# A change to a kernel

A Trainium2 kernel in raw Bass. Each change is traced through the code before it is run; then its result is given, and at the end why.

## The inputs

From the reference program:

~~~python
kernel_name = 'mk_conv_seq_d2_conv_nchw64_r2_2a6a9c'
~~~

The reference program's inputs, by name, type and shape:

~~~text
x: float32 [8, 32, 128, 128]
L0_conv_conv_w: float32 [72, 32]
L0_conv_bn_gamma: float32 [72]
L0_conv_bn_beta: float32 [72]
L0_conv_bn_mean: float32 [72]
L0_conv_bn_var: float32 [72]
L0_conv_lamb_l: float32 [32]
L0_conv_lamb_h: float32 [32]
L0_conv_inside_all: float32 [32, 1, 1]
L1_conv_w1: float32 [32, 32, 20, 20]
~~~

## The kernel

This version passes the check below. Parts that the changes do not touch are left out, as marked.

~~~python
from contextlib import ExitStack
import numpy as np
import concourse.bass as bass
from concourse import mybir
N, C, H = 8, 32, 128
MODES = 20
GROUPS, TAPS = 8, 9
J, Q, S = 4, 3, 2
SQ = S * Q
NP = SQ * 2 * J + 2 * J
NU = 2 * MODES + 4
NEDGE = 2 * (S * MODES + 1)
NDATA = SQ * NU + 2 * NEDGE
KT = TAPS + 1
KROWS = KT * J
PLANE = SQ * MODES
ND, NA, NB = 2 * PLANE, 3 * SQ * 8, 4 * PLANE
NTERM = 9
HALF = 33
NW = 2 * HALF
NF = 21 * 2
TRIPLES = 11
BPAD = 32
REACH = 4
CPAD = C + 2 * REACH
WSHARES = N - 2
WSTEP = S * Q * MODES // WSHARES
O_LT = 0
O_ID = 64
O_RU = O_ID + 128
O_RE = O_RU + S * 2 * NU
O_BAS = O_RE + NEDGE
O_BT = O_BAS + 3 * PLANE
O_TW = O_BT + N * N
O_LH = O_TW + NW
NC128 = O_LH + 3 * H
O_TAB = 0
O_MA = ND + NA + NB
O_MB, O_MC = O_MA + H, O_MA + 2 * H
O_PICK = O_MA + 3 * H
NC40 = O_PICK + GROUPS * TAPS
P_L, P_H, P_IN = 0, C, 2 * C
P_GAMMA = 3 * C
P_BETA, P_MEAN, P_VAR = P_GAMMA + GROUPS, P_GAMMA + 2 * GROUPS, P_GAMMA + 3 * GROUPS
NPAR = P_GAMMA + 4 * GROUPS
def frequency(s, j, q):
    a = min(Q * j + q, MODES // 2)
    return a if s == 0 else (MODES - a) % MODES
def column(s, b):
    return b if s == 0 else (MODES - b) % MODES
def gaussian():
    k = np.exp(-0.5 * np.arange(-REACH, REACH + 1, dtype=np.float32) ** 2)
    return (k / k.sum()).astype(np.float64)
def blur_matrix(n):
    k = gaussian()
    m = np.zeros((n, n))
    for o in range(n):
        for i in range(2 * REACH + 1):
            m[o, min(max(o + i - REACH, 0), n - 1)] += k[i]
    return m
def constants():
# ... lines 62 to 149 left out
    narrow[:, O_PICK:] = np.tile(t[:, None] == np.arange(TAPS)[None], (1, GROUPS))
    return wide, narrow
def hartley_conv_kernel(nc, x, wide, narrow, params, conv_wt, mix_w, out):
    fp32 = mybir.dt.float32
    ALU = mybir.AluOpType
    ACT = mybir.ActivationFunctionType
    AX = mybir.AxisListType
    HC = C // 2
    G1 = 8
    NG1 = C // G1
    def view(ap, *dims):
        return bass.AP(tensor=ap.tensor, offset=ap.offset, ap=[ap.ap[0], *[list(d) for d in dims]])
    def from_(n, least):
        return not isinstance(n, int) or n >= least
    ctx = ExitStack()
    with ctx:
        def sb(name, shape):
            return ctx.enter_context(nc.sbuf_tensor(name, shape, fp32))
        def sem(name):
            return ctx.enter_context(nc.semaphore(name))
# ... lines 170 to 175 left out
        w_raw = sb("w_raw", [128, S * Q * MODES, CPAD])
# ... lines 177 to 183 left out
        bn = sb("bn", [KROWS, 2, GROUPS])
# ... lines 185 to 202 left out
        mixin = sb("mixin", [128, Q * MODES, J, 3, N])
        mixed = sb("mixed", [Q * C, N, S * J, BPAD])
        modes = sb("modes", [128, 2, C + 1, NF])
        cols = sb("cols", [3 * NF, 2, TRIPLES, NW])
        rows = sb("rows", [H, 2, C, H])
        ps = ctx.enter_context(nc.psum_tensor("ps", [128, 8, 512], fp32))
        consts_in, params_in, narrow_in, rest_in, weights_in = map(
            sem, ("consts_in", "params_in", "narrow_in", "rest_in", "weights_in"))
        x_in = [sem(f"x_in{i}") for i in range(4)]
        x_first, idle_ready = sem("x_first"), sem("idle_ready")
        freq_out, turned_y = sem("freq_out"), sem("turned_y")
        s1_done, y_out, s2_first, s2_done, pool_done, data_out = map(
            sem, ("s1_done", "y_out", "s2_first", "s2_done", "pool_done", "data_out"))
        setup, root_done, lf_done, k_step, bn_done, tanh_done, kb_done = map(
            sem, ("setup", "root_done", "lf_done", "k_step", "bn_done", "tanh_done", "kb_done"))
        coef_done, coef_used, f_step, parts_done, spread_done, acc_done, last_share = map(
            sem, ("coef_done", "coef_used", "f_step", "parts_done", "spread_done", "acc_done", "last_share"))
        pairs_done, blur_step = map(sem, ("pairs_done", "blur_step"))
        zeroed, mixin_dve, mixin_act, mix_done, mixed_act, mixed_dve = map(
            sem, ("zeroed", "mixin_dve", "mixin_act", "mix_done", "mixed_act", "mixed_dve"))
        turned, modes_act, modes_dve, t_done, cols_act, cols_dve = map(
            sem, ("turned", "modes_act", "modes_dve", "t_done", "cols_act", "cols_dve"))
        f_done, rows_act, rows_dve = map(sem, ("f_done", "rows_act", "rows_dve"))
        out_done = [sem(f"out_done{i}") for i in range(2)]
        B_DATA, B_LF, B_COEF = 4, 5, 6
        B_T, B_F = 3, (5, 6, 7)
        K_LINKS, F_LINKS = 3, 5
        wide_row = k_wide[:, 0:1]
        def const(offset, *dims, rows_=128):
            return view(k_wide[0:rows_, offset:offset + 1], *dims)
        block = ctx.enter_context(nc.Block())
        CHUNKS = [(s, t, (6 if t == 0 else (5 if s < 2 else 4))) for t in (0, 6) for s in range(3)]
        FIRST = 18
        PLACED = (1, 3, 3, 4, 5, 5)
        ROUND = 5
        def data_at(sq):
            if sq == 0:
                return ps[:, B_LF, GROUPS * TAPS:GROUPS * TAPS + NU]
            return ps[:, B_DATA, sq * NU:(sq + 1) * NU]
        @block.sync
        def _(sp):
            by_row = x.rearrange("n c h w -> n h c w")
            def load_images(n, u, lo, hi):
                return sp.dma_start(view(x_ring[:, u, lo * H:lo * H + 1], (H, hi - lo), (1, H)),
                                    by_row[n, :, lo:hi, :])
            def load(n, u, half):
                if from_(n, 2):
                    sp.wait_ge(s1_done, (n - 2) * NG1 + (half + 1) * NG1 // 2)
                load_images(n, u, half * HC, (half + 1) * HC).then_inc(x_in[2 * u + half], 16)
            sp.dma_start(k_wide[:, 0:O_BAS], wide[:, 0:O_BAS]).then_inc(consts_in, 16)
            load_images(0, 0, 0, G1).then_inc(x_first, 16)
            load_images(0, 0, G1, HC).then_inc(x_in[0], 16)
            load(0, 0, 1)
            load(1, 1, 0)
            sp.dma_start(par[:, :], params).then_inc(params_in, 16)
            sp.dma_start(conv_sb[:, :], conv_wt).then_inc(params_in, 16)
            sp.dma_start(k_narrow[:, :], narrow).then_inc(narrow_in, 16)
            load(1, 1, 1)
            sp.dma_start(k_wide[:, O_BAS:], wide[:, O_BAS:]).then_inc(rest_in, 16)
            load(2, 0, 0)
            sp.dma_start(w_raw[:, :, :], mix_w).then_inc(weights_in, 16)
            load(2, 0, 1)
            for n in range(3, N):
                for half in range(2):
                    load(n, n % 2, half)
            def store(n, u):
                for lo, hi, placed in ((0, FIRST, PLACED[1]), (FIRST, C, ROUND)):
                    sp.wait_ge(rows_act, n * ROUND + placed)
                    sp.wait_ge(rows_dve, n * ROUND + placed)
                    dst = out[bass.ds(n, 1), lo:hi, :, :]
                    sp.dma_start(dst.rearrange("a c h w -> h (a c) w"), rows[:, u, lo:hi, :]
                                 ).then_inc(out_done[u], 16)
            with sp.Fori(0, N // 2) as it:
                for u in range(2):
                    store(it * 2 + u, u)
            for u in range(2):
                sp.wait_ge(out_done[u], 32 * (N // 2))
        @block.tensor
        def _(pe):
            def keep_busy(count):
                for _ in range(count):
                    nc.tensor.matmul(ps[:, 0, 0:256], idle[:, 0:128], idle[:, :], start=True, stop=True)
            def stage1(n, it, u, g):
                if isinstance(n, int) and n == 0 and g == 0:
                    pe.wait_ge(x_first, 16)
                elif g % 2 == 0 or (isinstance(n, int) and n == 0):
                    pe.wait_ge(x_in[2 * u + g // 2], it * 16 + 16)
                if from_(n, 1) or g >= 2:
                    pe.wait_ge(freq_out, n * NG1 + g - 1)
                for half in range(2):
                    at = (g * G1 + half * G1 // 2) * H
                    last = nc.tensor.matmul(ps[half * 64:half * 64 + 64, g % 2, :], const(O_LT, (1, 64)),
                                            x_ring[:, u, at:at + G1 // 2 * H], start=True, stop=True)
                last.then_inc(s1_done, 1)
            def turn_group(n, u, g):
                pe.wait_ge(freq_out, n * NG1 + g + 1)
                if from_(n, 1) or g >= 2:
                    pe.wait_ge(y_out, n * NG1 + g - 1)
                for i in range(G1 // 2):
                    last = nc.tensor.transpose(ps[:, 2 + g % 2, i * 128:(i + 1) * 128],
                                               freq[:, g % 2, i * H:(i + 1) * H], const(O_ID, (1, 128)))
                last.then_inc(turned_y, 1)
            def coefficients(m):
                pe.wait_ge(kb_done, m + 1)
                if from_(m, 1):
                    pe.wait_ge(coef_used, m)
                nc.tensor.matmul(ps[:, B_COEF, 0:ND + NA], kb[:, :], k_narrow[:, 0:ND + NA], start=True, stop=True)
                nc.tensor.matmul(ps[:, B_COEF + 1, 0:NB], kb[:, :], k_narrow[:, ND + NA:O_MA],
                                 start=True, stop=True).then_inc(coef_done, 1)
            def stage2(n, u, quarter):
                if quarter == 0:
                    pe.wait_ge(y_out, (n + 1) * NG1)
                    if from_(n, 1):
                        pe.wait_ge(data_out, n)
                if quarter < 3:
                    for sq in (2 * quarter, 2 * quarter + 1):
                        for cs in range(2):
                            last = nc.tensor.matmul(data_at(sq),
                                                    y_sb[:, u, (sq * 2 + cs) * J:(sq * 2 + cs + 1) * J, :],
                                                    const(O_RU + ((sq // Q) * 2 + cs) * NU, (1, NU)),
                                                    start=(cs == 0), stop=(cs == 1))
                        if sq == 0:
                            last.then_inc(s2_first, 1)
                else:
                    for r in range(2):
                        at = SQ * NU + r * NEDGE
                        last = nc.tensor.matmul(ps[:, B_DATA, at:at + NEDGE],
                                                y_sb[:, u, NP - 2 * J + r * J:NP - J + r * J, :],
                                                const(O_RE, (1, NEDGE)), start=True, stop=True)
                    last.then_inc(s2_done, 1)
            def filter_logits(n):
                if not from_(n, 1):
                    pe.wait_ge(params_in, 32)
                pe.wait_ge(pool_done, n + 1)
                if from_(n, 1):
                    pe.wait_ge(k_step, (n - 1) * K_LINKS + 1)
                nc.tensor.matmul(ps[0:KROWS, B_LF, 0:GROUPS * TAPS], view(pooled[:, 0:1], (0, KROWS)),
                                 conv_sb[:, :], start=True, stop=True).then_inc(lf_done, 1)
            def load_step(n, it, u):
                stage1(n, it, u, 0)
                stage2(n - 1, 1 - u, 0)
                stage1(n, it, u, 1)
                turn_group(n, u, 0)
                stage2(n - 1, 1 - u, 1)
                filter_logits(n - 1)
                stage1(n, it, u, 2)
                turn_group(n, u, 1)
                stage2(n - 1, 1 - u, 2)
                stage1(n, it, u, 3)
                turn_group(n, u, 2)
                stage2(n - 1, 1 - u, 3)
                coefficients(n - 1)
                turn_group(n, u, 3)
            pe.wait_ge(idle_ready, 1)
            keep_busy(3)
            pe.wait_ge(consts_in, 16)
            for g in range(NG1 + 1):
                if g < NG1:
                    stage1(0, 0, 0, g)
                if g > 0:
                    turn_group(0, 0, g - 1)
            load_step(1, 0, 1)
            with pe.Fori(1, N // 2) as it:
                for u in range(2):
                    load_step(it * 2 + u, it, u)
            stage2(N - 1, 1, 0)
            filter_logits(N - 1)
            for quarter in (1, 2, 3):
                stage2(N - 1, 1, quarter)
            coefficients(N - 1)
            keep_busy(8)
            pe.wait_ge(rest_in, 16)
            pe.wait_ge(parts_done, N)
            keep_busy(8)
            pe.wait_ge(blur_step, WSHARES * REACH)
            pe.wait_ge(mixin_dve, 1)
            pe.wait_ge(mixin_act, 1)
            for b in range(MODES):
                for q in range(Q):
# ... lines 382 to 387 left out
                if b % 8 == 7 or b == MODES - 1:
                    last.then_inc(mix_done, 1)
            def to_columns(n, u):
                pe.wait_ge(modes_act, n + 1)
                pe.wait_ge(modes_dve, n + 1)
                if from_(n, 1):
                    pe.wait_ge(cols_act, n)
                    pe.wait_ge(cols_dve, n)
                for t in range(TRIPLES):
                    last = nc.tensor.matmul(ps[0:3 * NF, B_T + t // 6, (t % 6) * NW:(t % 6 + 1) * NW],
                                            modes[:, u, 3 * t:3 * t + 3, :], const(O_TW, (1, NW)),
                                            start=True, stop=True)
                    if t in (5, TRIPLES - 1):
                        last.then_inc(t_done, 1)
            def to_rows(n, u):
                pe.wait_ge(cols_act, n + 1)
                pe.wait_ge(cols_dve, n + 1)
                for k, (s, t, nt) in enumerate(CHUNKS):
                    if k >= 3:
                        pe.wait_ge(rows_dve if k % 2 == 0 else rows_act, n * ROUND + PLACED[k - 3])
                    elif from_(n, 1):
                        pe.wait_ge(rows_dve if k % 2 == 0 else rows_act, (n - 1) * ROUND + PLACED[k + 3])
                    nc.tensor.matmul(ps[:, B_F[k % 3], 0:nt * NW],
                                     const(O_LH + s * H, (1, H), rows_=3 * NF), cols[:, u, t:t + nt, :],
                                     start=True, stop=True).then_inc(f_done, 1)
            pe.wait_ge(mixed_dve, 1)
            pe.wait_ge(mixed_act, 1)
            keep_busy(6)
            to_columns(0, 0)
            for n in (1, 2):
                to_columns(n, n % 2)
                to_rows(n - 1, (n - 1) % 2)
            with pe.Fori(1, 3) as it:
                for u in (1, 0):
                    n = it * 2 + (2 - u)
                    to_columns(n, u)
                    to_rows(n - 1, 1 - u)
            to_columns(N - 1, 1)
            to_rows(N - 2, 0)
            to_rows(N - 1, 1)
        def slot_view(n, part, sj, count):
            at = mixed_t[part, bass.ds(n, 1), sj * C:sj * C + 1]
            return view(at, (C, count), (1, C))
        def place_modes(copy, quadrants, n, u, sem_done):
            for quad in quadrants:
                cs, v = quad // 2, quad % 2
                part = slice(32 * quad, 32 * quad + 32)
                for q in range(Q):
                    rows_q = slice(q * C, q * C + C)
                    for s in range(S):
                        js = [j for j in range(J) if (Q * j + q <= MODES // 2 if s == 0
                                                      else 0 < Q * j + q < MODES // 2)]
                        c = Q * js[0] + q
                        at = 2 * ((c if s == 0 else MODES - c) + v) + cs
                        step = 2 * Q if s == 0 else -2 * Q
                        last = copy(view(modes[part, u, 0, at:at + 1], (step, len(js)), (NF, C)),
                                    slot_view(n, rows_q, s * J + js[0], len(js)))
            last.then_inc(sem_done, 1)
        def place_rows(copy, k, u):
            s, t, nt = CHUNKS[k]
            return copy(view(rows[:, u, 3 * t + s, 0:1], (3 * H, nt), (H - HALF, 2), (1, HALF)),
                        view(ps[:, B_F[k % 3], 0:1], (NW, nt), (HALF, 2), (1, HALF)))
        def unmix(copy, bank):
            b0, nb = bank * 8, min(8, MODES - bank * 8)
            copy(view(mixed[:, 0, 0, b0:b0 + 1], (BPAD, J), (S * J * BPAD, N), (1, nb)),
                 view(ps[0:Q * C, bank, 0:1], (2 * N, J), (1, N), (2 * J * N, nb)))
            skip = 0
            if bank == 0:
                skip = 1
                copy(view(mixed[:, 0, J, 0:1], (BPAD, J), (S * J * BPAD, N)),
                     view(ps[0:Q * C, 0, N:N + 1], (2 * N, J), (1, N)))
            first, at = MODES - b0 - skip, N + skip * 2 * J * N
            return copy(view(mixed[:, 0, J, first:first + 1], (BPAD, J), (S * J * BPAD, N), (-1, nb - skip)),
                        view(ps[0:Q * C, bank, at:at + 1], (2 * N, J), (1, N), (2 * J * N, nb - skip)))
        def place_parts(copy, j):
            part = slice(C * j, C * j + C)
            return copy(view(mixin[part, 0, j, 0, 0:1], (N, 2), (J * 3 * N, Q * MODES), (1, N)),
                        view(acc[part, 0, 0:1], (Q * MODES, 2), (1, Q * MODES), (PLANE, N)))
        def place_minus_odd(j):
            part = slice(C * j, C * j + C)
            return nc.scalar.mul(view(mixin[part, 0, j, 2, 0:1], (J * 3 * N, Q * MODES), (1, N)),
                                 view(acc[part, 0, 0:1], (1, Q * MODES), (PLANE, N)), -1.0)
        @block.scalar
        def _(act):
            act.wait_ge(setup, 1)
            nc.scalar.activation(bn[:, 0, :], bn[:, 1, :], ACT.Sqrt).then_inc(root_done, 1)
            def keep_freq(n, g):
                act.wait_ge(s1_done, n * NG1 + g + 1)
                nc.scalar.copy(freq[:, g % 2, :], ps[:, g % 2, :]).then_inc(freq_out, 1)
            def keep_y(n, u, g):
                act.wait_ge(turned_y, n * NG1 + g + 1)
                nc.scalar.copy(view(y_sb[:, u, 0, g * G1:g * G1 + 1], (1, G1 // 2), (G1 // 2, 2), (C, NP)),
                               view(ps[:, 2 + g % 2, 0:1], (128, G1 // 2), (64, 2), (1, NP))).then_inc(y_out, 1)
            def pool(m, u):
                act.wait_ge(s2_first, m + 1)
                nc.scalar.copy(data[:, u, 0:NU], data_at(0))
                nc.scalar.mul(pooled[:, :], ps[0:C, B_LF, GROUPS * TAPS:GROUPS * TAPS + 1], 1.0 / (H * H)
                              ).then_inc(pool_done, 1)
            def tanh(m):
                act.wait_ge(bn_done, m + 1)
                nc.scalar.activation(lf_tanh[:, :], lf_bn[:, :], ACT.Tanh).then_inc(tanh_done, 1)
            def keep_data(m, u):
                act.wait_ge(s2_done, m + 1)
                nc.scalar.copy(data[:, u, NU:], ps[:, B_DATA, NU:NDATA]).then_inc(data_out, 1)
            def load_step(n, u):
                keep_freq(n, 0)
                pool(n - 1, 1 - u)
                keep_freq(n, 1)
                keep_y(n, u, 0)
                keep_freq(n, 2)
                tanh(n - 1)
                keep_y(n, u, 1)
                keep_freq(n, 3)
                keep_y(n, u, 2)
                keep_data(n - 1, 1 - u)
                keep_y(n, u, 3)
            for g in range(NG1 + 1):
                if g < NG1:
                    keep_freq(0, g)
                if g > 0:
                    keep_y(0, 0, g - 1)
            load_step(1, 1)
            with act.Fori(1, N // 2) as it:
                for u in range(2):
                    load_step(it * 2 + u, u)
            pool(N - 1, 1)
            tanh(N - 1)
            keep_data(N - 1, 1)
            act.wait_ge(last_share, 1)
            act.wait_ge(zeroed, 2)
            for j in range(J):
                place_minus_odd(j)
            place_parts(nc.scalar.copy, J - 1).then_inc(mixin_act, 1)
            act.wait_ge(mix_done, 1)
            unmix(nc.scalar.copy, 0)
            act.wait_ge(mix_done, 3)
            unmix(nc.scalar.copy, 2).then_inc(mixed_act, 1)
            def modes_step(n, u):
                if from_(n, 2):
                    act.wait_ge(t_done, n * 2 - 2)
                place_modes(nc.scalar.copy, (0, 1), n, u, modes_act)
            def cols_step(n, u):
                act.wait_ge(t_done, n * 2 + 1)
                nc.scalar.copy(cols[:, u, 0:6, :], ps[0:3 * NF, B_T, 0:6 * NW]).then_inc(cols_act, 1)
            def rows_step(n, u, it):
                if from_(it, 1):
                    act.wait_ge(out_done[u], it * 32)
                for k in (0, 2, 4):
                    act.wait_ge(f_done, n * 6 + k + 1)
                    place_rows(nc.scalar.copy, k, u).then_inc(
                        rows_act, PLACED[k] - (PLACED[k - 2] if k >= 2 else 0))
            act.wait_ge(turned, 1)
            modes_step(0, 0)
            modes_step(1, 1)
            cols_step(0, 0)
            act.wait_ge(turned, 2)
            for n in (1, 2):
                modes_step(n + 1, (n + 1) % 2)
                cols_step(n, n % 2)
                rows_step(n - 1, (n - 1) % 2, 0)
            with act.Fori(1, 3) as it:
                for u in (1, 0):
                    n = it * 2 + (2 - u)
                    modes_step(n + 1, 1 - u)
                    cols_step(n, u)
                    rows_step(n - 1, 1 - u, it)
            cols_step(N - 1, 1)
            for n in (N - 2, N - 1):
                rows_step(n, n % 2, n // 2)
        @block.vector
        def _(dve):
            tt, tr = nc.vector.tensor_tensor, nc.vector.tensor_reduce
            nc.vector.memset(idle[:, :], 0.5).then_inc(idle_ready, 1)
            dve.wait_ge(params_in, 32)
            dve.wait_ge(narrow_in, 16)
            par_g = [par[:, o:o + GROUPS] for o in (P_GAMMA, P_BETA, P_MEAN, P_VAR)]
            nc.vector.tensor_scalar(bn[:, 1, :], par_g[3], 1e-5, None, ALU.add).then_inc(setup, 1)
            nc.vector.scalar_tensor_tensor(gain[:, 0, :], par[:, P_IN:P_IN + C], 1.0, par[:, P_L:P_L + C],
                                           op0=ALU.add, op1=ALU.mult)
            tt(gain[:, 1, :], par[:, P_IN:P_IN + C], par[:, P_L:P_L + C], ALU.mult)
            nc.vector.tensor_scalar(gain[:, 2, :], par[:, P_H:P_H + C], 1.0, None, ALU.add).then_inc(setup, 1)
            dve.wait_ge(root_done, 1)
            nc.vector.reciprocal(lf[:, :], bn[:, 0, :]).then_inc(setup, 1)
            dve.wait_ge(setup, 3)
            def gains(i):
                return view(gain[:, i, 0:1], (0, J), (1, C))
            tt(bn[:, 0, :], par_g[0], lf[:, :], ALU.mult).then_inc(setup, 1)
            tt(view(kb_mul[:, 0:1], (C, J), (1, C)), gains(0),
               view(k_narrow[:, O_MA:O_MA + 1], (C, J), (1, C)), ALU.mult)
            tt(view(kb_add[:, 0:1], (C, J), (1, C)), gains(1),
               view(k_narrow[:, O_MC:O_MC + 1], (C, J), (1, C)), ALU.mult)
            tt(view(kb_tmp[:, 0:1], (C, J), (1, C)), gains(2),
               view(k_narrow[:, O_MB:O_MB + 1], (C, J), (1, C)), ALU.mult).then_inc(setup, 1)
            dve.wait_ge(setup, 5)
            tt(kb_add[:, :], kb_add[:, :], kb_tmp[:, :], ALU.add)
            tt(pick[:, :, :], view(bn[:, 0, 0:1], (1, GROUPS), (0, TAPS)),
               view(k_narrow[:, O_PICK:O_PICK + 1], (TAPS, GROUPS), (1, TAPS)), ALU.mult)
            tt(lf_bn[:, :], par_g[2], bn[:, 0, :], ALU.mult).then_inc(setup, 1)
            dve.wait_ge(setup, 6)
            tt(bn[:, 1, :], par_g[1], lf_bn[:, :], ALU.subtract).then_inc(setup, 1)
            dve.wait_ge(setup, 7)
            def taps(n):
                base = n * K_LINKS
                dve.wait_ge(lf_done, n + 1)
                tt(lf_all[:, :], ps[0:KROWS, B_LF, 0:GROUPS * TAPS],
                   view(pick[:, 0, 0:1], (1, GROUPS * TAPS)), ALU.mult).then_inc(k_step, 1)
                dve.wait_ge(k_step, base + 1)
                tr(lf[:, :], view(lf_all[:, 0:1], (TAPS, GROUPS), (1, TAPS)), AX.X, ALU.add).then_inc(k_step, 1)
                dve.wait_ge(k_step, base + 2)
                tt(lf_bn[:, :], lf[:, :], bn[:, 1, :], ALU.add).then_inc(bn_done, 1)
                dve.wait_ge(tanh_done, n + 1)
                tt(view(kb_tmp[:, 0:1], (C, J), (J, GROUPS), (1, C // GROUPS)),
                   view(lf_tanh[:, 0:1], (0, J), (1, GROUPS), (0, C // GROUPS)),
                   view(kb_mul[:, 0:1], (C, J), (J, GROUPS), (1, C // GROUPS)), ALU.mult).then_inc(k_step, 1)
                dve.wait_ge(k_step, base + 3)
                tt(kb[:, :], kb_tmp[:, :], kb_add[:, :], ALU.add).then_inc(kb_done, 1)
            def combine(m, u):
                base = m * F_LINKS
                entry = lambda at, *dims: view(data[:, u, at:at + 1], *dims)
                low = lambda at, *dims: view(ps[:, B_COEF, at:at + 1], *dims)
                edge = SQ * NU
                dve.wait_ge(coef_done, m + 1)
                dve.wait_ge(data_out, m + 1)
                tt(view(prod_a[:, 0, 0:1], (8 * SQ, 3), (8, SQ), (1, 4)), entry(2 * MODES, (0, 3), (NU, SQ), (1, 4)),
                   low(ND, (8 * SQ, 3), (8, SQ), (1, 4)), ALU.mult)
                tt(view(prod_a[:, 0, 4:5], (8, 3 * SQ), (1, 4)),
                   entry(edge + NEDGE // 2 - 1, (0, 3 * SQ), (NEDGE // 2, 4)),
                   low(ND + 4, (8, 3 * SQ), (1, 4)), ALU.mult).then_inc(f_step, 1)
                tt(view(terms[:, 0, 0:1], (MODES, SQ), (PLANE, 2), (1, MODES)),
                   entry(0, (NU, SQ), (MODES, 2), (1, MODES)),
                   low(0, (MODES, SQ), (PLANE, 2), (1, MODES)), ALU.mult)
                for s in range(S):
                    at = s * Q * MODES
                    last = tt(view(terms[:, 2, at:at + 1], (PLANE, 4), (MODES, Q), (1, MODES)),
                              entry(edge + s * MODES, (NEDGE // 2, 4), (0, Q), (1, MODES)),
                              view(ps[:, B_COEF + 1, at:at + 1], (PLANE, 4), (MODES, Q), (1, MODES)), ALU.mult)
                last.then_inc(coef_used, 1)
                dve.wait_ge(f_step, base + 1)
                tr(coef_a[:, :], prod_a[:, :, :], AX.X, ALU.add).then_inc(f_step, 1)
                dve.wait_ge(f_step, base + 2)
                tt(view(terms[:, 6, 0:1], (MODES, 3 * SQ), (1, MODES)), view(coef_a[:, 0:1], (1, 3 * SQ), (0, MODES)),
                   const(O_BAS, (MODES, 3 * SQ), (1, MODES)), ALU.mult).then_inc(f_step, 1)
                dve.wait_ge(f_step, base + 3)
                tr(xht[:, :], view(terms[:, 0, 0:1], (1, PLANE), (PLANE, NTERM)), AX.X, ALU.add).then_inc(f_step, 1)
                dve.wait_ge(f_step, base + 4)
                if from_(m, 2):
                    dve.wait_ge(acc_done, m - 1)
                half = Q * MODES
                tt(parts[:, u, 0, :], xht[:, 0:half], xht[:, half:], ALU.subtract).then_inc(f_step, 1)
                tt(parts[:, u, 1, :], xht[:, 0:half], xht[:, half:], ALU.add).then_inc(parts_done, 1)
            weight = [float(w) for w in gaussian()[REACH:]]
            def blur_weights(share):
                lo = w_raw[:, bass.ds(share * WSTEP, 1), REACH:REACH + 1]
                to = view(w_sb[:, bass.ds(share * WSTEP, 1), 0:1], (1, WSTEP * C))
                for k in range(1, REACH + 1):
                    dve.wait_ge(pairs_done, share * REACH + k)
                    if k > 1:
                        dve.wait_ge(blur_step, share * REACH + (k - 1))
                    nc.vector.scalar_tensor_tensor(
                        to if k == REACH else w_acc[:, :],
                        view(lo, (CPAD, WSTEP), (1, C)) if k == 1 else w_acc[:, :],
                        weight[k - 1] / weight[k],
                        view(w_pair[:, k - 1, 0, 0:1], (1, WSTEP * C)),
                        op0=ALU.mult, op1=ALU.add).then_inc(blur_step, 1)
            def load_step(m, u):
                combine(m, u)
                taps(m + 1)
                blur_weights(m)
            dve.wait_ge(rest_in, 16)
            taps(0)
            dve.wait_ge(weights_in, 16)
            for m in range(2):
                load_step(m, m)
            with dve.Fori(1, N // 2 - 1) as it:
                for u in range(2):
                    load_step(it * 2 + u, u)
            taps(N - 1)
            for m in (N - 2, N - 1):
                combine(m, m % 2)
            dve.wait_ge(acc_done, N - 1)
            dve.wait_ge(parts_done, N)
            dve.wait_ge(f_step, N * F_LINKS)
            share = blur_matrix(N)[:, N - 1]
            for k in np.flatnonzero(share):
                last = nc.vector.scalar_tensor_tensor(
                    acc[:, int(k), :], view(parts[:, 1, 0, 0:1], (1, PLANE)), float(share[k]), acc[:, int(k), :],
                    op0=ALU.mult, op1=ALU.add)
            last.then_inc(last_share, 1)
            dve.wait_ge(last_share, 1)
            dve.wait_ge(zeroed, 2)
            for j in range(J - 1):
                last = place_parts(nc.vector.tensor_copy, j)
            last.then_inc(mixin_dve, 1)
            dve.wait_ge(mix_done, 2)
            unmix(nc.vector.tensor_copy, 1).then_inc(mixed_dve, 1)
            dve.wait_ge(mixed_dve, 1)
            dve.wait_ge(mixed_act, 1)
            def turn(lo, hi):
                size = (hi - lo) * S * J * C
                nc.vector.transpose(view(mixed_t[0:Q * C, lo, 0:1], (1, size)),
                                    view(mixed[:, lo, 0, 0:1], (1, size))).then_inc(turned, 1)
            def modes_step(n, u):
                if from_(n, 2):
                    dve.wait_ge(t_done, n * 2 - 2)
                place_modes(nc.vector.tensor_copy, (2, 3), n, u, modes_dve)
            def cols_step(n, u):
                dve.wait_ge(t_done, n * 2 + 2)
                nc.vector.tensor_copy(cols[:, u, 6:TRIPLES, :],
                                      ps[0:3 * NF, B_T + 1, 0:(TRIPLES - 6) * NW]).then_inc(cols_dve, 1)
            def rows_step(n, u, it):
                if from_(it, 1):
                    dve.wait_ge(out_done[u], it * 32)
                for k in (1, 3, 5):
                    dve.wait_ge(f_done, n * 6 + k + 1)
                    place_rows(nc.vector.tensor_copy, k, u).then_inc(
                        rows_dve, PLACED[k] - (PLACED[k - 2] if k >= 2 else 0))
            turn(0, 2)
            dve.wait_ge(turned, 1)
            modes_step(0, 0)
            modes_step(1, 1)
            cols_step(0, 0)
            turn(2, N)
            dve.wait_ge(turned, 2)
            for n in (1, 2):
                modes_step(n + 1, (n + 1) % 2)
                cols_step(n, n % 2)
                rows_step(n - 1, (n - 1) % 2, 0)
            with dve.Fori(1, 3) as it:
                for u in (1, 0):
                    n = it * 2 + (2 - u)
                    modes_step(n + 1, 1 - u)
                    cols_step(n, u)
                    rows_step(n - 1, 1 - u, it)
            cols_step(N - 1, 1)
            for n in (N - 2, N - 1):
                rows_step(n, n % 2, n // 2)
        @block.gpsimd
        def _(pool):
            tt = nc.gpsimd.tensor_tensor
            nc.gpsimd.memset(mixin[:, :, :, :, :], 0.0)
            nc.gpsimd.memset(mixed[:, :, :, :], 0.0).then_inc(zeroed, 1)
            nc.gpsimd.memset(modes[:, :, :, :], 0.0)
            nc.gpsimd.memset(rows[:, :, :, :], 0.0).then_inc(zeroed, 1)
            pool.wait_ge(rest_in, 16)
            def spread_step(n, u):
                pool.wait_ge(parts_done, n + 1)
                pool.wait_ge(f_step, (n + 1) * F_LINKS)
                src = view(parts[:, u, 0, 0:1], (0, N), (1, PLANE))
                weight = view(k_wide[:, bass.ds(n * N + O_BT, 1)] if not isinstance(n, int) else
                              const(O_BT + n * N, (1, 1)), (1, N), (0, PLANE))
                if not from_(n, 1):
                    tt(acc[:, :, :], src, weight, ALU.mult).then_inc(acc_done, 1)
                    return
                pool.wait_ge(acc_done, n)
                tt(spread[:, :, :], src, weight, ALU.mult).then_inc(spread_done, 1)
                pool.wait_ge(spread_done, n)
                tt(acc[:, :, :], acc[:, :, :], spread[:, :, :], ALU.add).then_inc(acc_done, 1)
            def pair_step(share):
                for k in range(1, REACH + 1):
                    if from_(share, 1):
                        pool.wait_ge(blur_step, (share - 1) * REACH + k)
                    lo, hi = (view(w_raw[:, bass.ds(share * WSTEP, 1), REACH + d:REACH + d + 1], (CPAD, WSTEP), (1, C))
                              for d in (-k, k))
                    tt(w_pair[:, k - 1, :, :], lo, hi, ALU.add).then_inc(pairs_done, 1)
            pool.wait_ge(weights_in, 16)
            pair_step(0)
            spread_step(0, 0)
            pair_step(1)
            with pool.Fori(0, N // 2 - 2) as it:
                for m, u in ((it * 2 + 1, 1), (it * 2 + 2, 0)):
                    spread_step(m, u)
                    pair_step(m + 1)
            spread_step(N - 3, 1)
            spread_step(N - 2, 0)
def kernel(**inputs):
# ... lines 763 to 768 left out
    mix_w = w1[:, :, a_at[:, :, :, None], b_at[None, :, None, :]]
    mix_w = mix_w.transpose(2, 0, 3, 4, 5, 1).reshape(J * C, S * Q * MODES, C)
    edges = [0] * REACH + list(range(C)) + [C - 1] * REACH
    mix_w = np.ascontiguousarray(mix_w[:, :, edges])
    def per_channel(a):
        return np.broadcast_to(np.asarray(a).reshape(1, C), (KROWS, C))
    def per_tap(a):
        a = np.asarray(a).reshape(GROUPS, TAPS).T
        return np.repeat(np.concatenate([a, a[:1]], 0), J, axis=0)
# ... lines 778 to 789 left out
    args = [nc.dram_tensor(k, a.shape, mybir.dt.from_np(a.dtype), kind="ExternalInput").ap()
            for k, a in arrays.items()]
    out = nc.dram_tensor("out", (N, C, H, H), mybir.dt.float32, kind="ExternalOutput").ap()
# ... lines 793 to 796 left out
~~~

## The check

Each version is built for the chip and then run in the instruction-level simulator with its race detector on. The run must end, and the outputs must be finite and agree with the reference within bounds. A version can fail by a data race, a semaphore race, a deadlock, NaN or inf, wrong values, a read of memory that it has not written, or a refusal by the build. The simulator fills memory that was never written with NaN and refuses most reads of bytes that still belong to an earlier tile.

## Change 1, to the kernel above

~~~diff
--- before.py
+++ after.py
@@ -259,12 +259,13 @@
             sp.dma_start(k_narrow[:, :], narrow).then_inc(narrow_in, 16)
             load(1, 1, 1)
             sp.dma_start(k_wide[:, O_BAS:], wide[:, O_BAS:]).then_inc(rest_in, 16)
-            load(2, 0, 0)
-            sp.dma_start(w_raw[:, :, :], mix_w).then_inc(weights_in, 16)
-            load(2, 0, 1)
-            for n in range(3, N):
+            part = S * Q * MODES // 2
+            for n in range(2, N):
                 for half in range(2):
                     load(n, n % 2, half)
+                if n < 4:
+                    cut = slice((n - 2) * part, (n - 1) * part)
+                    sp.dma_start(w_raw[:, cut, :], mix_w[:, cut, :]).then_inc(weights_in, 16)
             def store(n, u):
                 for lo, hi, placed in ((0, FIRST, PLACED[1]), (FIRST, C, ROUND)):
                     sp.wait_ge(rows_act, n * ROUND + placed)
@@ -365,6 +366,7 @@
             with pe.Fori(1, N // 2) as it:
                 for u in range(2):
                     load_step(it * 2 + u, it, u)
+            keep_busy(2)
             stage2(N - 1, 1, 0)
             filter_logits(N - 1)
             for quarter in (1, 2, 3):
@@ -399,10 +401,13 @@
                                             start=True, stop=True)
                     if t in (5, TRIPLES - 1):
                         last.then_inc(t_done, 1)
-            def to_rows(n, u):
-                pe.wait_ge(cols_act, n + 1)
-                pe.wait_ge(cols_dve, n + 1)
-                for k, (s, t, nt) in enumerate(CHUNKS):
+            def to_rows(n, u, part):
+                if part == 0:
+                    pe.wait_ge(cols_act, n + 1)
+                else:
+                    pe.wait_ge(cols_dve, n + 1)
+                for k in range(3 * part, 3 * part + 3):
+                    s, t, nt = CHUNKS[k]
                     if k >= 3:
                         pe.wait_ge(rows_dve if k % 2 == 0 else rows_act, n * ROUND + PLACED[k - 3])
                     elif from_(n, 1):
@@ -414,21 +419,20 @@
             pe.wait_ge(mixed_act, 1)
             keep_busy(6)
             to_columns(0, 0)
-            for n in (1, 2):
-                to_columns(n, n % 2)
-                to_rows(n - 1, (n - 1) % 2)
-            with pe.Fori(1, 3) as it:
-                for u in (1, 0):
-                    n = it * 2 + (2 - u)
-                    to_columns(n, u)
-                    to_rows(n - 1, 1 - u)
-            to_columns(N - 1, 1)
-            to_rows(N - 2, 0)
-            to_rows(N - 1, 1)
+            def write_step(n, u):
+                to_rows(n, u, 0)
+                to_columns(n + 1, 1 - u)
+                to_rows(n, u, 1)
+            write_step(0, 0)
+            with pe.Fori(0, N // 2 - 1) as it:
+                for n, u in ((it * 2 + 1, 1), (it * 2 + 2, 0)):
+                    write_step(n, u)
+            to_rows(N - 1, 1, 0)
+            to_rows(N - 1, 1, 1)
         def slot_view(n, part, sj, count):
             at = mixed_t[part, bass.ds(n, 1), sj * C:sj * C + 1]
             return view(at, (C, count), (1, C))
-        def place_modes(copy, quadrants, n, u, sem_done):
+        def place_modes(copy, quadrants, n, u):
             for quad in quadrants:
                 cs, v = quad // 2, quad % 2
                 part = slice(32 * quad, 32 * quad + 32)
@@ -442,7 +446,7 @@
                         step = 2 * Q if s == 0 else -2 * Q
                         last = copy(view(modes[part, u, 0, at:at + 1], (step, len(js)), (NF, C)),
                                     slot_view(n, rows_q, s * J + js[0], len(js)))
-            last.then_inc(sem_done, 1)
+            return last
         def place_rows(copy, k, u):
             s, t, nt = CHUNKS[k]
             return copy(view(rows[:, u, 3 * t + s, 0:1], (3 * H, nt), (H - HALF, 2), (1, HALF)),
@@ -469,8 +473,6 @@
                                  view(acc[part, 0, 0:1], (1, Q * MODES), (PLANE, N)), -1.0)
         @block.scalar
         def _(act):
-            act.wait_ge(setup, 1)
-            nc.scalar.activation(bn[:, 0, :], bn[:, 1, :], ACT.Sqrt).then_inc(root_done, 1)
             def keep_freq(n, g):
                 act.wait_ge(s1_done, n * NG1 + g + 1)
                 nc.scalar.copy(freq[:, g % 2, :], ps[:, g % 2, :]).then_inc(freq_out, 1)
@@ -506,6 +508,8 @@
                     keep_freq(0, g)
                 if g > 0:
                     keep_y(0, 0, g - 1)
+            act.wait_ge(setup, 1)
+            nc.scalar.activation(bn[:, 0, :], bn[:, 1, :], ACT.Sqrt).then_inc(root_done, 1)
             load_step(1, 1)
             with act.Fori(1, N // 2) as it:
                 for u in range(2):
@@ -516,44 +520,51 @@
             act.wait_ge(last_share, 1)
             act.wait_ge(zeroed, 2)
             for j in range(J):
-                place_minus_odd(j)
-            place_parts(nc.scalar.copy, J - 1).then_inc(mixin_act, 1)
+                last = place_minus_odd(j)
+            last.then_inc(mixin_act, 1)
             act.wait_ge(mix_done, 1)
             unmix(nc.scalar.copy, 0)
             act.wait_ge(mix_done, 3)
             unmix(nc.scalar.copy, 2).then_inc(mixed_act, 1)
-            def modes_step(n, u):
-                if from_(n, 2):
+            def modes_step(n, u, k):
+                if from_(n, 2) and k == 0:
                     act.wait_ge(t_done, n * 2 - 2)
-                place_modes(nc.scalar.copy, (0, 1), n, u, modes_act)
+                last = place_modes(nc.scalar.copy, (0 + k,), n, u)
+                if k == 1:
+                    last.then_inc(modes_act, 1)
             def cols_step(n, u):
                 act.wait_ge(t_done, n * 2 + 1)
                 nc.scalar.copy(cols[:, u, 0:6, :], ps[0:3 * NF, B_T, 0:6 * NW]).then_inc(cols_act, 1)
-            def rows_step(n, u, it):
-                if from_(it, 1):
+            def rows_step(n, u, it, chunks):
+                if from_(it, 1) and chunks[0] < 3:
                     act.wait_ge(out_done[u], it * 32)
-                for k in (0, 2, 4):
+                for k in chunks:
                     act.wait_ge(f_done, n * 6 + k + 1)
                     place_rows(nc.scalar.copy, k, u).then_inc(
                         rows_act, PLACED[k] - (PLACED[k - 2] if k >= 2 else 0))
+            def write_step(n, u, it):
+                rows_step(n, u, it, (0, 2))
+                modes_step(n + 2, u, 0)
+                cols_step(n + 1, 1 - u)
+                rows_step(n, u, it, (4,))
+                modes_step(n + 2, u, 1)
             act.wait_ge(turned, 1)
-            modes_step(0, 0)
-            modes_step(1, 1)
+            modes_step(0, 0, 0)
+            modes_step(0, 0, 1)
+            modes_step(1, 1, 0)
             cols_step(0, 0)
+            modes_step(1, 1, 1)
             act.wait_ge(turned, 2)
-            for n in (1, 2):
-                modes_step(n + 1, (n + 1) % 2)
-                cols_step(n, n % 2)
-                rows_step(n - 1, (n - 1) % 2, 0)
-            with act.Fori(1, 3) as it:
-                for u in (1, 0):
-                    n = it * 2 + (2 - u)
-                    modes_step(n + 1, 1 - u)
-                    cols_step(n, u)
-                    rows_step(n - 1, 1 - u, it)
+            for n in (0, 1):
+                write_step(n, n, 0)
+            act.wait_ge(turned, 3)
+            with act.Fori(1, N // 2 - 1) as it:
+                for u in range(2):
+                    write_step(it * 2 + u, u, it)
+            rows_step(N - 2, 0, N // 2 - 1, (0, 2))
             cols_step(N - 1, 1)
-            for n in (N - 2, N - 1):
-                rows_step(n, n % 2, n // 2)
+            rows_step(N - 2, 0, N // 2 - 1, (4,))
+            rows_step(N - 1, 1, N // 2 - 1, (0, 2, 4))
         @block.vector
         def _(dve):
             tt, tr = nc.vector.tensor_tensor, nc.vector.tensor_reduce
@@ -601,8 +612,7 @@
                    view(kb_mul[:, 0:1], (C, J), (J, GROUPS), (1, C // GROUPS)), ALU.mult).then_inc(k_step, 1)
                 dve.wait_ge(k_step, base + 3)
                 tt(kb[:, :], kb_tmp[:, :], kb_add[:, :], ALU.add).then_inc(kb_done, 1)
-            def combine(m, u):
-                base = m * F_LINKS
+            def combine_products(m, u):
                 entry = lambda at, *dims: view(data[:, u, at:at + 1], *dims)
                 low = lambda at, *dims: view(ps[:, B_COEF, at:at + 1], *dims)
                 edge = SQ * NU
@@ -622,12 +632,15 @@
                               entry(edge + s * MODES, (NEDGE // 2, 4), (0, Q), (1, MODES)),
                               view(ps[:, B_COEF + 1, at:at + 1], (PLANE, 4), (MODES, Q), (1, MODES)), ALU.mult)
                 last.then_inc(coef_used, 1)
+            def combine_sum(m, u):
+                base = m * F_LINKS
                 dve.wait_ge(f_step, base + 1)
                 tr(coef_a[:, :], prod_a[:, :, :], AX.X, ALU.add).then_inc(f_step, 1)
                 dve.wait_ge(f_step, base + 2)
                 tt(view(terms[:, 6, 0:1], (MODES, 3 * SQ), (1, MODES)), view(coef_a[:, 0:1], (1, 3 * SQ), (0, MODES)),
                    const(O_BAS, (MODES, 3 * SQ), (1, MODES)), ALU.mult).then_inc(f_step, 1)
                 dve.wait_ge(f_step, base + 3)
+                dve.wait_ge(coef_used, m + 1)
                 tr(xht[:, :], view(terms[:, 0, 0:1], (1, PLANE), (PLANE, NTERM)), AX.X, ALU.add).then_inc(f_step, 1)
                 dve.wait_ge(f_step, base + 4)
                 if from_(m, 2):
@@ -650,7 +663,8 @@
                         view(w_pair[:, k - 1, 0, 0:1], (1, WSTEP * C)),
                         op0=ALU.mult, op1=ALU.add).then_inc(blur_step, 1)
             def load_step(m, u):
-                combine(m, u)
+                combine_products(m, u)
+                combine_sum(m, u)
                 taps(m + 1)
                 blur_weights(m)
             dve.wait_ge(rest_in, 16)
@@ -658,12 +672,15 @@
             dve.wait_ge(weights_in, 16)
             for m in range(2):
                 load_step(m, m)
+            dve.wait_ge(weights_in, 32)
             with dve.Fori(1, N // 2 - 1) as it:
                 for u in range(2):
                     load_step(it * 2 + u, u)
+            combine_products(N - 2, 0)
             taps(N - 1)
-            for m in (N - 2, N - 1):
-                combine(m, m % 2)
+            combine_sum(N - 2, 0)
+            combine_products(N - 1, 1)
+            combine_sum(N - 1, 1)
             dve.wait_ge(acc_done, N - 1)
             dve.wait_ge(parts_done, N)
             dve.wait_ge(f_step, N * F_LINKS)
@@ -675,7 +692,7 @@
             last.then_inc(last_share, 1)
             dve.wait_ge(last_share, 1)
             dve.wait_ge(zeroed, 2)
-            for j in range(J - 1):
+            for j in range(J):
                 last = place_parts(nc.vector.tensor_copy, j)
             last.then_inc(mixin_dve, 1)
             dve.wait_ge(mix_done, 2)
@@ -686,41 +703,49 @@
                 size = (hi - lo) * S * J * C
                 nc.vector.transpose(view(mixed_t[0:Q * C, lo, 0:1], (1, size)),
                                     view(mixed[:, lo, 0, 0:1], (1, size))).then_inc(turned, 1)
-            def modes_step(n, u):
-                if from_(n, 2):
+            def modes_step(n, u, k):
+                if from_(n, 2) and k == 0:
                     dve.wait_ge(t_done, n * 2 - 2)
-                place_modes(nc.vector.tensor_copy, (2, 3), n, u, modes_dve)
+                last = place_modes(nc.vector.tensor_copy, (2 + k,), n, u)
+                if k == 1:
+                    last.then_inc(modes_dve, 1)
             def cols_step(n, u):
                 dve.wait_ge(t_done, n * 2 + 2)
                 nc.vector.tensor_copy(cols[:, u, 6:TRIPLES, :],
                                       ps[0:3 * NF, B_T + 1, 0:(TRIPLES - 6) * NW]).then_inc(cols_dve, 1)
-            def rows_step(n, u, it):
-                if from_(it, 1):
+            def rows_step(n, u, it, chunks):
+                if from_(it, 1) and chunks[0] < 3:
                     dve.wait_ge(out_done[u], it * 32)
-                for k in (1, 3, 5):
+                for k in chunks:
                     dve.wait_ge(f_done, n * 6 + k + 1)
                     place_rows(nc.vector.tensor_copy, k, u).then_inc(
                         rows_dve, PLACED[k] - (PLACED[k - 2] if k >= 2 else 0))
+            def write_step(n, u, it):
+                rows_step(n, u, it, (1,))
+                modes_step(n + 2, u, 0)
+                cols_step(n + 1, 1 - u)
+                rows_step(n, u, it, (3, 5))
+                modes_step(n + 2, u, 1)
             turn(0, 2)
             dve.wait_ge(turned, 1)
-            modes_step(0, 0)
-            modes_step(1, 1)
+            modes_step(0, 0, 0)
+            modes_step(0, 0, 1)
+            modes_step(1, 1, 0)
             cols_step(0, 0)
-            turn(2, N)
+            modes_step(1, 1, 1)
+            turn(2, 4)
             dve.wait_ge(turned, 2)
-            for n in (1, 2):
-                modes_step(n + 1, (n + 1) % 2)
-                cols_step(n, n % 2)
-                rows_step(n - 1, (n - 1) % 2, 0)
-            with dve.Fori(1, 3) as it:
-                for u in (1, 0):
-                    n = it * 2 + (2 - u)
-                    modes_step(n + 1, 1 - u)
-                    cols_step(n, u)
-                    rows_step(n - 1, 1 - u, it)
+            write_step(0, 0, 0)
+            turn(4, N)
+            write_step(1, 1, 0)
+            dve.wait_ge(turned, 3)
+            with dve.Fori(1, N // 2 - 1) as it:
+                for u in range(2):
+                    write_step(it * 2 + u, u, it)
+            rows_step(N - 2, 0, N // 2 - 1, (1,))
             cols_step(N - 1, 1)
-            for n in (N - 2, N - 1):
-                rows_step(n, n % 2, n // 2)
+            rows_step(N - 2, 0, N // 2 - 1, (3, 5))
+            rows_step(N - 1, 1, N // 2 - 1, (1, 3, 5))
         @block.gpsimd
         def _(pool):
             tt = nc.gpsimd.tensor_tensor
@@ -753,6 +778,7 @@
             pair_step(0)
             spread_step(0, 0)
             pair_step(1)
+            pool.wait_ge(weights_in, 32)
             with pool.Fori(0, N // 2 - 2) as it:
                 for m, u in ((it * 2 + 1, 1), (it * 2 + 2, 0)):
                     spread_step(m, u)
~~~

### Trace

1. The diff, in order.
- sync: `w_raw` is loaded in two slices of `part` = 60 rows. Each adds 16 to `weights_in`, after the loads of n=2 and n=3.
- tensor: `keep_busy(2)` (bank 0) before the tail `stage2`. `to_rows` is split into halves, and `write_step` puts `to_columns(n + 1, …)` between them (banks 3 to 7; `cols_*`, `t_done`, `f_done`).
- `place_modes` returns its last instruction.
- scalar: Sqrt moves after image 0 (`setup`, `root_done`). It keeps only `place_minus_odd` on `mixin`, and takes split `modes_step`, `rows_step`, `write_step`.
- vector: `combine` is split and gains a `coef_used` wait. There is a `weights_in` 32 wait, the tail is reordered, `place_parts` runs for all J, and `turn` runs three times.
- gpsimd: a `weights_in` 32 wait after `pair_step(1)`.

2. Weight slices by range. S*Q*MODES = 120, WSHARES = 6, WSTEP = 20. Slice 0 is rows 0..59 (shares 0, 1, 2), slice 1 rows 60..119 (shares 3, 4, 5). Before the 32 waits, Pool runs `pair_step(0)` and `pair_step(1)`, rows 0..39, and vector runs `blur_weights(0)` and `(1)`, also rows 0..39. Everything later follows `wait_ge(weights_in, 32)`. The ranges suit the counts, provided that 16 means slice 0.

3. Does 16 mean slice 0? The sync order is load(2,0,0), load(2,0,1), slice 0, load(3,1,0), load(3,1,1), slice 1. Both slices do `.then_inc(weights_in, 16)` on one semaphore. Waits in between: load(3,1,0) needs `s1_done` >= (3-2)*4+2 = 6, and load(3,1,1) needs 8. Neither is a wait on `weights_in`. The question is whether `s1_done` = 8 implies that some engine has passed `weights_in` >= 16.

4. The chain behind `s1_done` = 8. That value comes from stage1(1, g=3) on the PE. It waits `x_in[3]` >= 16 only at g=2, and `freq_out` >= 1*4+3-1 = 6, which is scalar's keep_freq(1,1). Earlier in PE load_step(1) come stage2(0, quarters 0 to 2), which need `y_out` >= 4, and filter_logits(0), which needs `params_in` and `pool_done` >= 1. turn_group(1,0) and (1,1) need `freq_out` 5 and 6 and, for groups 0 and 1 of n=1, `y_out` 3 and 4. Scalar before keep_freq(1,1) has Sqrt (`setup` 1, from vector after params and narrow) and pool(0) (`s2_first` 1). turn_group(1,1) comes before stage1(1,3) and needs only those scalar steps.
None of these waits depends on vector or Pool passing `weights_in`. Vector's `setup` 1 comes long before its `dve.wait_ge(weights_in, 16)`, and coefficients(0), which needs `kb_done`, comes after stage1(1,3).

5. So slice 1 can be issued while slice 0 is in flight and while `dve.wait_ge(weights_in, 16)` and `pool.wait_ge(weights_in, 16)` are pending. Could the shared queue order them? The Trainium skill's page "DMA: Bandwidth & Descriptors" says completion is not FIFO per issuing engine. It also says that two DMAs in flight on one semaphore let early engine completions of the later one fill the count, and it asks for one semaphore per in-flight slot. A count of 16 can thus be made up from both slices, and Pool may then read rows of slice 0 not yet landed. This stands as a wait that different increments can meet.

6. Do the other shared DMA semaphores show the same shape? `params_in` takes two increments, but its waits are for 32, the whole total. `x_in[0]`: load(2,0,0) waits `s1_done` >= 2, whose stage1(0, g=1) waited `x_in[0]` >= 16, so it is ordered. `out_done[u]`: store(n+2) needs `rows_act` and `rows_dve` >= (n+2)*5+3. Both writers wait `out_done[u]` >= it*32 before that, since scalar's first chunks are (0, 2) and vector's are (1,), all with chunks[0] < 3. Only `weights_in` is exposed.

7. Does sync deadlock? Slice 1 needs `s1_done` 8, which by step 4 is independent of it. Vector waits for 32 before combine of m=2, and Pool before its loop. PE then resumes. No cycle.

8. `keep_busy(2)` writes bank 0. The previous PE step, turn_group(7, 3), waited `freq_out` >= 32, so scalar has finished every read of bank 0. Closed.

9. Sqrt later. Vector waits `root_done` before taps(0); scalar needs taps(0) only at tanh(0), inside load_step(1) and after Sqrt. No cycle. `bn[:, 1, :]` is rewritten only after `setup` 6, which lies behind `root_done`. Closed.

10. Split combine. `combine_sum` waits `f_step` and `coef_used` >= m+1, so `terms` is complete. In the tail, combine_products(6) precedes taps(7). taps(7) needs `lf_done` 8: filter_logits(7) wants `pool_done` 8 and `k_step` >= 19, and taps(6) has already made it 21. The preceding coefficients(6) wants `kb_done` 7, already given. Overwriting `kb` follows the `coef_done` 7 wait in combine_products(6). Closed.

11. `mixin`: scalar writes part index 2, vector indices 0 and 1 for all j; both only read `acc`, and both wait `zeroed` 2. PE waits both counts. Scalar acts after `last_share`. Closed.

12. Output pipeline, first trip. PE to_columns(0) gives `t_done` 2. to_rows(0, part 0) needs `cols_act` 1 and reads cols t 0..5, which scalar wrote. to_columns(1) needs modes 2 and both cols 1, giving `t_done` 4. to_rows(0, part 1) follows `cols_dve` 1: chunk 3 needs `rows_act` 1, chunk 4 `rows_dve` 3, chunk 5 `rows_act` 3. Scalar reaches 1, 3 from chunks 0, 2 and vector reaches 3 from chunk 1, all before the cols waits. No cycle.

13. Middle and last trips. For n=3, modes_step(5) waits `t_done` 8, meaning to_columns(3) is done, so modes[:, 1] is free. Cols of n=4 wait `t_done` 9 and 10, behind PE's to_rows(2) in issue order, and the skill says that MATMULs complete in program order. PE's loop ends at n=6, making columns 7 (`t_done` 16); both copying engines end their loops at 5 and handle 6 and 7 in the tail. Counts agree.

14. `turned`: 1 covers images 0, 1; 2 covers 2, 3; 3 covers 4..7. Scalar's modes_step(3) follows 2 and modes_step(4) follows 3; vector likewise. Closed.

15. Weighing. The only fault found is `weights_in`: the 16 waits on vector and Pool face two unordered DMA increments. A stale read of `w_raw` would follow from the same cause, but the semaphore ambiguity is what a detector meets first. What remains uncertain is whether the detector treats two DMAs on one queue as ordered. The forecast is a semaphore race.

Verdict before the run: it fails with a semaphore race (chance of passing: 23 in 100).

### Result

The version failed with a semaphore race.

~~~text
SemaphoreRace: DVE (I-1166) waits for semaphore $104 weights_in >= 16, which can be met by SP (I-66) (incremented it to 16) and also by SP (I-71) (incremented it to 32): on hardware the wait may pass after either.
~~~

## Trying a fix

Step 5 found it. DVE's wait for weights_in >= 16 can be met by SP (I-66), slice 0, or with increments of SP (I-71), slice 1. Slice 1 must be ordered after slice 0's increments; an SP wait does that for DVE and Pool alike.

~~~diff
--- before.py
+++ after.py
@@ -265,4 +265,6 @@
                     load(n, n % 2, half)
                 if n < 4:
+                    if n == 3:
+                        sp.wait_ge(weights_in, 16)
                     cut = slice((n - 2) * part, (n - 1) * part)
                     sp.dma_start(w_raw[:, cut, :], mix_w[:, cut, :]).then_inc(weights_in, 16)
~~~

Slice 1 is issued only after weights_in has reached 16, so all of that count comes from slice 0 and both 16 waits are sound. The waits for 32 still need both slices. The new SP wait depends only on a DMA already issued, so it adds no cycle. The remaining risk is a second fault hidden in the reordered output steps, whose counts agree when traced. Chance of passing: 90 in 100.

The patched version passed the check.

The run confirms that ordering slice 1 after slice 0's landing closes the race, and no second fault showed; the patched version was not run on a chip. The patch cures the fault, giving up the overlap of the two slices and holding back later loads on SP's queue. "Slice 1 must be ordered" is too strong: a semaphore for each slice, with each wait moved to its own, would also separate the counts.

## Why change 1 failed

The Trainium skill's page "DMA: Bandwidth & Descriptors" gives the deciding rule: only the full increment of a DMA shows that its data has landed, and a later DMA in flight on the same semaphore can fill an earlier one's count. On a chip the wait could therefore pass before rows 0 to 59 have all landed, and shares 0 and 1 could read stale rows (not run). Before the change a single weights DMA counted on `weights_in`.

The trace in hindsight. Steps 3 to 5 decided it and hold: 120 rows, 60 per slice, 20 per share; `s1_done` 6 and 8. The result settles the doubt in step 15: sharing SP's queue does not order the two DMAs' increments for the detector. The Pool wait has the same shape but is not named in the message. The patched version keeps every other edit of the change and passes, which agrees with the closures in steps 8 to 14 without proving each alone. The cause rests on no left-out line.

To carry over. When one DMA load is split into pieces that share a semaphore, check for each partial wait whether a later piece can be issued before that wait has passed and before the earlier piece has landed; if it can, the partial count does not say which piece landed.
